# A change to a kernel

A Trainium2 kernel in raw Bass. Each change is traced through the code before it is run; then its result is given, and at the end why.

## The inputs

From the reference program:

~~~python
kernel_name = 'mk_sandwich_d1_jaxref_r4_07a4d1'
_drawn_inputs = setup_inputs
def setup_inputs(seed: int=0):
    np.random.seed(seed)
    _w = jnp.asarray
    def _L0_attn_setup():
        import jax, jax.numpy as jnp
        import numpy as np
        from jax import lax
        BLOCK_LEN = 128
        NEG_INF = -1000000000.0
        key = jax.random.key(seed)
        ks = jax.random.split(key, 8)
        N, L, Dm = (2, 2048, 1024)
        W, H, dh = (256, 16, 64)
        s = lambda fan: 1.0 / np.sqrt(fan)
        return {'inputs': jax.random.normal(ks[0], (N, L, Dm), jnp.float32), 'conv_w': jax.random.normal(ks[1], (3, Dm, 3 * W), jnp.float32) * s(3 * Dm), 'conv_b': jnp.zeros((3 * W,), jnp.float32), 'wq': jax.random.normal(ks[2], (W, H, dh), jnp.float32) * s(W), 'bq': jnp.zeros((H, dh), jnp.float32), 'wk': jax.random.normal(ks[3], (W, H, dh), jnp.float32) * s(W), 'bk': jnp.zeros((H, dh), jnp.float32), 'wv': jax.random.normal(ks[4], (W, H, dh), jnp.float32) * s(W), 'bv': jnp.zeros((H, dh), jnp.float32), 'wo': jax.random.normal(ks[5], (H, dh, W), jnp.float32) * s(H * dh), 'bo': jnp.zeros((W,), jnp.float32), 'proj_w': jax.random.normal(ks[6], (W, Dm), jnp.float32) * s(W), 'proj_b': jnp.zeros((Dm,), jnp.float32)}
    _L0_attn_in = _L0_attn_setup()
    def _L0_ffn_setup():
        import jax, jax.numpy as jnp
        import numpy as np
        LORA_R = 16
        SCALE = 16.0 / np.sqrt(16.0)
        NUM_EXPERTS = 4
        TOP_K = 2
        IN_F = 1024
        OUT_F = 1024
        key = jax.random.key(seed)
        k_x, k_a, k_b, k_r = jax.random.split(key, 4)
        x = jax.random.normal(k_x, (2, 512, IN_F), dtype=jnp.float32)
        A = jax.random.normal(k_a, (NUM_EXPERTS, LORA_R, IN_F), dtype=jnp.float32) * (1.0 / np.sqrt(IN_F))
        B = jax.random.normal(k_b, (NUM_EXPERTS, OUT_F, LORA_R), dtype=jnp.float32) * 0.02
        Wr = jax.random.normal(k_r, (NUM_EXPERTS, IN_F), dtype=jnp.float32) * 0.02
        return {'x': x, 'A': A, 'B': B, 'Wr': Wr}
    _L0_ffn_in = _L0_ffn_setup()
    _d = {'L0_attn_inputs': _L0_attn_in['inputs'], 'L0_attn_conv_w': _L0_attn_in['conv_w'], 'L0_attn_conv_b': _L0_attn_in['conv_b'], 'L0_attn_wq': _L0_attn_in['wq'], 'L0_attn_bq': _L0_attn_in['bq'], 'L0_attn_wk': _L0_attn_in['wk'], 'L0_attn_bk': _L0_attn_in['bk'], 'L0_attn_wv': _L0_attn_in['wv'], 'L0_attn_bv': _L0_attn_in['bv'], 'L0_attn_wo': _L0_attn_in['wo'], 'L0_attn_bo': _L0_attn_in['bo'], 'L0_attn_proj_w': _L0_attn_in['proj_w'], 'L0_attn_proj_b': _L0_attn_in['proj_b'], 'L0_ffn_A': _L0_ffn_in['A'], 'L0_ffn_B': _L0_ffn_in['B'], 'L0_ffn_Wr': _L0_ffn_in['Wr']}
    _x0 = _d['L0_attn_inputs']
    _d['L0_attn_inputs'] = jax.random.normal(jax.random.fold_in(jax.random.key(seed), 1), (4, 512, 1024), dtype=_x0.dtype)
    del _x0
    return _d
def setup_inputs(seed=0):
    import zlib
    import numpy as np
    out = dict(_drawn_inputs(seed))
    spreads = {'L0_attn_conv_b': (0.0, 0.1),
     'L0_attn_bq': (0.0, 0.1),
     'L0_attn_bk': (0.0, 0.1),
     'L0_attn_bv': (0.0, 0.1),
     'L0_attn_bo': (0.0, 0.1),
     'L0_attn_proj_b': (0.0, 0.1)}
    factors = {}
    for name, (base, spread) in spreads.items():
        noise = np.random.default_rng([zlib.crc32(name.encode()), seed]).standard_normal(out[name].shape)
        drawn = base * np.exp(spread * noise) if base else spread * noise
        out[name] = jnp.asarray(drawn.astype(out[name].dtype))
    for name, factor in factors.items():
        out[name] = (out[name] * factor).astype(out[name].dtype)
    return out
~~~

## The kernel

This version passes the check below. Parts that the changes do not touch are left out, as marked.

~~~python
import concourse.bass as bass
from concourse import mybir
from contextlib import ExitStack
F32 = mybir.dt.float32
I32 = mybir.dt.int32
F32R = mybir.dt.float32r
ALU = mybir.AluOpType
ACT = mybir.ActivationFunctionType
AX = mybir.AxisListType
P = 128
NB, L, D = 4, 512, 1024
TB = L // P
KD = D // P
W = 256
KW = W // P
NC = 3 * KW
C_ORDER = [4, 5, 0, 1, 2, 3]
TAPS = 3
FILT = 4
J_ORDER = [0, 3, 1, 2]
L2 = L // 2
H, DH = 16, 64
HP = H // 2
E, R = 4, 16
ER = E * R
# ... lines 26 to 30 left out
QK_SCALE = 1.0 / DH ** 0.5
NEG_INF = -1e9 / QK_SCALE
CHUNK = 512
# ... lines 34 to 41 stand in the diff
        self.sem, self.where, self.items, self.count = sem, where, [], 0
    def wait(self, *name):
        assert name in self.where, name
        self.items.append(("wait", name))
    def do(self, ins, *names):
        if names:
            self.count += 1
            for n in names:
                assert n not in self.where, n
                self.where[n] = (self.sem, self.count)
        self.items.append(("do", ins, self.sem if names else None, 1))
    def dma(self, out, in_, sem, counts, *names):
        counts[sem.name] = counts.get(sem.name, 0) + 16
        for n in names:
            self.where[n] = (sem, counts[sem.name])
        self.items.append(("do", lambda e: e.dma_start(out, in_), sem, 16))
    def emit(self, eng):
        seen = {}
        for item in self.items:
            if item[0] == "wait":
                sem, value = self.where[item[1]]
                if seen.get(sem.name, 0) < value:
                    eng.wait_ge(sem, value)
                    seen[sem.name] = value
# ... lines 66 to 69 left out
def build(nc, x, conv_w, wq, wk, wv, wo, proj_w, biases, proj_b, aw, b_t, out):
    with ExitStack() as ctx:
        def sb(name, shape, dt=F32):
            return ctx.enter_context(nc.sbuf_tensor(name, shape, dt))
        def sem(name):
            return ctx.enter_context(nc.semaphore(name))
        ident = sb("ident", [P, P])
        mask = sb("mask", [P, P])
        bias = sb("bias", [P, NC + 3 * HP + KW])
        conv_bias = lambda c: bias[:, c:c + 1]
        head_bias = lambda j, h: bias[:, NC + j * HP + h:NC + j * HP + h + 1]
        out_bias = lambda m: bias[:, NC + 3 * HP + m:NC + 3 * HP + m + 1]
# ... lines 82 to 90 stand in the diff
        f_lo = sb("f_lo", [P, KD, FILT, L2], F32R)
        c_hi = sb("c_hi", [P, NC, L], F32R)
        c_lo = sb("c_lo", [P, NC, L], F32R)
        q_t = sb("q_t", [P, L])
        k_t = sb("k_t", [P, L])
        v = sb("v", [P, TB, H * DH])
        prob = sb("prob", [P, 2, TB, P])
        prob_t = sb("prob_t", [P, 2, TB * P])
        top = sb("top", [P, 2, TB])
        ntop = sb("ntop", [P, 2, TB])
        total = sb("total", [P, 2, TB])
        rtotal = sb("rtotal", [P, 2, TB])
# ... lines 103 to 106 left out
        work = [sb(f"work{t}", [P, D]) for t in range(TB)]
        y = [v[:, t, :] for t in range(TB)]
        x3_t = prob_t[:, :, :].rearrange("p g (k n) -> p (g k) n", n=P)
        m12 = q_t[:, :].rearrange("p (j n) -> p j n", j=2)
# ... lines 111 to 116 stand in the diff
        stats = sb("stats", [P, TB, 2, nc.vector.BN_STATS_DIM])
        varh = sb("varh", [P, TB])
        newton = sb("newton", [P, TB])
        PR = 2
        logits = sb("logits", [P, PR, E])
        above = sb("above", [P, PR, E, E])
        tied = sb("tied", [P, PR, E, E])
        before = sb("before", [P, PR, E, E])
# ... lines 125 to 129 left out
        mid = sb("mid", [P, PR, ER])
        mid2 = sb("mid2", [P, PR, 2 * ER], F32R)
# ... lines 132 to 141 left out
        where, counts = {}, {}
        pe = Queue(sem("pe_steps"), where)
        act = Queue(sem("act_steps"), where)
# ... lines 145 to 152 stand in the diff
        s_small = sem("s_small")
        s_lora = sem("s_lora")
        links = [0]
# ... lines 156 to 161 left out
        def mm3(dst, w_h, w_l, m_h, m_l, start, stop, *names):
            mm(dst, w_h, m_h, start, False)
            mm(dst, w_h, m_l, False, False)
            mm(dst, w_l, m_h, False, stop, *names)
        uses = dict.fromkeys(banks_of, 0)
        def take(kind):
            n = uses[kind]
            uses[kind] = n + 1
            if n >= 2:
                pe.wait(kind + " read", n - 2)
            return n, banks_of[kind][n % 2]
# ... lines 173 to 175 left out
        summed = nc.dram_tensor("summed_filters", (NC, 2, HALVES, P, CHUNK), F32, kind="Internal").ap()
        def tap_half(tap, c, half):
            rows = slice(half * HALF * P, (half + 1) * HALF * P)
            return conv_w[tap, rows, c * P:(c + 1) * P].rearrange("(k p) n -> p k n", p=P)
        chunks = []
        def conv_chunk(b, c, j, half):
            if j == 0:
                parts = [(0, tap_half(0, c, half))]
            elif j == 3:
                parts = [(0, tap_half(2, c, half))]
            else:
                parts = [(0, summed[c, j - 1, half].rearrange("p (k n) -> p k n", k=HALF))] if b else []
# ... lines 188 to 192 left out
        def plan_chunks(order):
            for name in order:
# ... lines 195 to 200 left out
                    chunks.append((name, CHUNK, [(0, row_tile(proj_w, name[4], name[3] * 512, 512))]))
                elif kind == "qk":
                    chunks.append((name, CHUNK, [(j * KW * P, columns_of(w, name[2] * P, P)) for j, w in enumerate((wq, wk))]))
# ... lines 204 to 279 stand in the diff
            sp.dma(aw_sb[:, :, :], aw.rearrange("(k p) n -> p k n", p=P), s_small, counts, ("small",))
            for half in range(2):
                sp.dma(prob[half * ER:(half + 1) * ER, :, :, :].rearrange("p g t n -> p (g t n)"), b_t,
# ... lines 283 to 305 left out
        def inverse_std(norm, b, t0, n):
            mv, rr, nmr = norms[norm]
            ts = slice(t0, t0 + n)
            for t in range(t0, t0 + n):
                dve.wait("stats", norm, b, t, 1)
            for t in range(t0, t0 + n):
                (link if t == t0 + n - 1 else dve.do)(lambda e, t=t: e.bn_aggr(mv[:, t, :], stats[:, t, :, :]))
            r, h, u = rr[:, ts], varh[:, ts], newton[:, ts]
            link(lambda e: e.tensor_scalar(h, mv[:, ts, 1], EPS, 0.5, ALU.add, ALU.mult))
            link(lambda e: e.tensor_scalar(r.bitcast(I32), h.bitcast(I32), -0.5, GUESS, ALU.mult, ALU.add))
            for _ in range(NEWTON_STEPS):
                link(lambda e: e.tensor_tensor(u, r, r, ALU.mult))
                link(lambda e: e.tensor_tensor(u, u, h, ALU.mult))
                link(lambda e: e.scalar_tensor_tensor(out=r, in0=u, scalar=1.5, in1=r, op0=ALU.subtract, op1=ALU.mult))
            dve.do(lambda e: e.scalar_tensor_tensor(out=nmr[:, ts], in0=mv[:, ts, 0], scalar=-1.0, in1=r,
                                                    op0=ALU.mult, op1=ALU.mult), (norm, b, t0, "std"))
        def scale_row(norm, b, t0, t, dst, src, *names):
            _, rr, nmr = norms[norm]
            act.wait(norm, b, t0, "std")
            act.do(lambda e: e.activation(dst, src, ACT.Identity, bias=nmr[:, t:t + 1], scale=rr[:, t:t + 1]), *names)
        def row_stats(norm, b, t, halves):
            for i, half in enumerate(halves):
                dve.do(lambda e, i=i, half=half: e.bn_stats(stats[:, t, i, :], half), ("stats", norm, b, t, i))
        def load_x(b, t):
# ... lines 330 to 335 stand in the diff
                row_stats("ln1", b, t, [work[t][:, 0:512], work[t][:, 512:1024]])
            inverse_std("ln1", b, 0, TB)
            for t in range(TB):
                scale_row("ln1", b, 0, t, work[t][:, :], work[t][:, :], ("ln1", b, t))
        def turn_x(b, kt):
            i = kt % 2
            buf = v[:, 0, :].rearrange("p (j n) -> p j n", j=FILT) if b == 0 and i else filt[:, :, :]
            pe.wait("ident")
            n, dst = take("turn")
            for t in range(TB):
                pe.wait("ln1", b, t)
                names = [("x turned", b, kt)] if t == TB - 1 else []
                pe.do(lambda e, t=t: e.transpose(dst[:, t * P:(t + 1) * P], work[t][:, kt * P:(kt + 1) * P], ident[:, :]), *names)
            act.wait("x turned", b, kt)
            if b or kt >= 2:
                for j in range(FILT):
                    act.wait("filt", *back(KD, b, kt, 2), j)
            act.do(lambda e: e.activation(xt[i][:, 1:L + 1], dst[:, :], ACT.Copy), ("xt", b, kt), ("turn read", n))
# ... lines 354 to 360 stand in the diff
                    eng.wait("f lo", *back(KD, b, kt, 1))
# ... lines 362 to 367 stand in the diff
                act.wait("filt", b, kt, j)
            act.do(lambda e: e.activation(f_hi[:, kt, :, :], buf, ACT.Copy), ("f hi", b, kt))
            dve.wait("f hi", b, kt)
            dve.do(lambda e: e.tensor_tensor(f_lo[:, kt, :, :], buf, f_hi[:, kt, :, :].bitcast(F32), ALU.subtract),
                   ("f lo", b, kt))
        def back(size, b, i, by):
            return divmod(b * size + i - by, size)
        def conv(b, turn, slot):
            c, j, half = C_ORDER[turn], J_ORDER[slot // HALVES], slot % HALVES
            outer_bank, inner_bank = conv_banks[turn % 2]
            if slot == 0:
                if turn >= 2:
                    pe.wait("conv read", b, turn - 2)
                elif turn == 1:
                    drained("stream")
                elif b:
                    for g in range(2):
                        pe.wait("scores read", b - 1, HP - 1, g)
            acc = outer_bank[:, (j // 3) * L2:(j // 3 + 1) * L2] if j in (0, 3) else inner_bank[:, (j - 1) * L2:j * L2]
            k, wh, wl = use_chunk("conv", b, c, j, half)
            for i in range(HALF):
                kt = half * HALF + i
                pe.wait("f lo", b, kt)
                last = half == HALVES - 1 and i == HALF - 1
                names = [("chunk used", k)] if i == HALF - 1 else []
                names += [("conv", b, c)] if last and slot == SLOTS - 1 else []
                cols = slice(i * P, (i + 1) * P)
                mm3(acc, wh[:, cols], wl[:, cols], f_hi[:, kt, j, :], f_lo[:, kt, j, :], half == 0 and i == 0, last, *names)
# ... lines 396 to 432 stand in the diff
            dve.wait("hi of", *done)
            names = [done] + ([("stream read", n)] if n is not None else [])
            dve.do(lambda e: e.scalar_tensor_tensor(out=lo, in0=acc, scalar=bias_col, in1=hi.bitcast(F32),
                                                    op0=ALU.add, op1=ALU.subtract), *names)
        def project_v(b, n, t):
            if n == 0 and t == 0:
                pe.wait("conv read", b, NC - 2)
            u, acc = take("v")
            toks = slice(t * P, (t + 1) * P)
            for kt in range(KW):
                k, wh, wl = use_chunk("v", b, n, kt)
# ... lines 444 to 448 left out
            act.wait("v full", b, n, t)
            if b:
# ... lines 451 to 479 stand in the diff
            for g in range(2):
                rows = slice(g * DH, (g + 1) * DH)
                pe.wait("qk sb", b, h, 0)
                pe.wait("qk sb", b, h, 1)
                if h:
                    pe.wait("scores read", b, h - 1, g)
# ... lines 486 to 489 left out
            for g in range(2):
                dve.wait("scores", b, h, g)
                if h:
                    dve.wait("prob turned", b, h - 1, g)
                for t in range(TB):
                    dve.do(lambda e, g=g, t=t: e.tensor_tensor_reduce(
                        prob[:, g, t, :], score_banks[g][:, t * P:(t + 1) * P], mask[:, :], 1.0, NEG_INF * 4,
                        ALU.add, ALU.max, top[:, g, t:t + 1]), *([("scores read", b, h, g)] if t == TB - 1 else []))
# ... lines 498 to 518 stand in the diff
                pe.wait("prob", b, h, g)
                for t in range(TB):
                    pe.do(lambda e, g=g, t=t, dst=dst: e.transpose(dst[:, t * P:(t + 1) * P], prob[:, g, t, :], ident[:, :]),
                          *([("prob turned", b, h, g)] if t == TB - 1 else []))
                dve.wait("prob turned", b, h, g)
                if h:
                    dve.wait("pv part", b, h - 1, g)
                dve.do(lambda e, g=g, dst=dst: e.tensor_copy(prob_t[:, g, :], dst[:, :]), ("prob t", b, h, g), ("turn read", n))
        def attend(b, h):
            n, acc = take("stream")
            for g in range(2):
                pe.wait("prob t", b, h, g)
# ... lines 531 to 540 left out
        def project_wo(b, h):
            if h == 0:
                drained("side")
            k, wh, wl = use_chunk("wo", b, h)
            pe.wait("o", b, h)
            for m in range(KW):
                cols = slice(m * P, (m + 1) * P)
# ... lines 548 to 553 left out
        def load_residual(b, t):
            if b + 1 < NB:
                sp.wait("x turned", b + 1, KD - 1)
            sp.dma(work[t][:, :], x[b * TB + t], s_work[t], counts, ("residual", b, t))
        def project_out(b, t0, n):
            for t in (t0, t0 + 1):
                u, acc = take("side")
                toks = slice(t * P, (t + 1) * P)
                for kt in range(KW):
                    k, wh, wl = use_chunk("proj", b, t0, n, kt)
                    pe.wait("po", b, kt)
# ... lines 565 to 591 stand in the diff
                n, dst = take("turn")
                for i in range(4):
# ... lines 594 to 596 left out
                act.wait("x3 turned", b, t, half)
                if t:
                    act.wait("mid", b, t - 1)
                act.do(lambda e, half=half, dst=dst: e.activation(x3_t[:, half * 4:(half + 1) * 4, :],
                                                                  dst[:, :].rearrange("p (k n) -> p k n", n=P), ACT.Copy),
                       ("x3_t", b, t, half), ("turn read", n))
        def lora_mid2(b, t):
            i = t % PR
            n, acc = take("side")
            for kt in range(KD):
# ... lines 607 to 615 stand in the diff
            other = logits[:, :, :].rearrange("p t (o j) -> p t o j", o=1).broadcast_to(wide)
            spread = lambda a, n: a[:, :].rearrange("p (t o) -> p t o", o=1).broadcast_to([P, PR, n])
            dve.wait("logits", b, t0 + 1)
# ... lines 619 to 640 left out
        def turn_mid(b, t0):
            n, dst = take("turn")
            pe.wait("mid2", b, t0)
# ... lines 644 to 646 left out
            act.wait("mid turned", b, t0)
            act.do(lambda e: e.activation(mid_t[:, :, :], dst[:, 0:PR * P].rearrange("p (t n) -> p t n", n=P), ACT.Copy),
                   ("mid_t", b, t0), ("turn read", n))
        def lora_out(b, t):
            pe.wait("mid_t", b, t - t % PR)
            pe.wait("lora lo")
            accs = []
            for j in range(2):
                u, acc = take("side")
                accs.append((u, acc))
# ... lines 657 to 684 stand in the diff
        def chunk_order():
            names = []
# ... lines 687 to 705 left out
            names.extend(("proj", NB - 1, t0, n, kt) for t0 in (0, 2) for n in range(2) for kt in range(KW))
            return names
# ... lines 708 to 718 stand in the diff
        plan_chunks(order)
        number.update((name, k) for k, name in enumerate(order))
# ... lines 721 to 734 stand in the diff
        dve.wait("before", E - 1)
        pe.wait("small")
        for t in range(TB):
            sp.wait("x turned", 0, KD - 1)
            load_x(1, t)
        done = 0
        for b in range(NB):
            conv_chunks(b, done, ALL)
# ... lines 743 to 766 stand in the diff
            finish_wo(b)
            for t in range(TB):
                load_residual(b, t)
        b = NB - 1
        for t0 in (0, 2):
# ... lines 772 to 786 stand in the diff
            block.tensor(pe.emit)
            block.scalar(act.emit)
# ... lines 789 to 817 left out
~~~

## The check

Each version is built for the chip and then run in the instruction-level simulator with its race detector on. The run must end, and the outputs must be finite and agree with the reference within bounds. A version can fail by a data race, a semaphore race, a deadlock, NaN or inf, wrong values, a read of memory that it has not written, or a refusal by the build. The simulator fills memory that was never written with NaN and refuses most reads of bytes that still belong to an earlier tile. The race detector takes semaphore waits and drains, with what follows from them, as order. Queue order serves between TensorE's matmuls and transposes, except in the row-tile case below; on another engine it does not order a compute instruction's write after an earlier compute instruction's read, whatever the distance. It also counts as data races, when nothing orders them, two engines on one PSUM bank and 32-partition quadrant, reads included; two matmuls from different row tiles of one tiling mode into one bank and quadrant; and two Pool instructions in which different Q7 cores both read or both write the same 16 partitions, the cores being counted from each operand's start partition. A wait on an engine's compute instruction covers its earlier compute instructions. Most reads of SBUF or PSUM bytes last written under another tensor's name are refused, padding included.

## Change 1, to the kernel above

~~~diff
--- before.py
+++ after.py
@@ -34,8 +34,10 @@
 HALF = CHUNK // P
 HALVES = KD // HALF
 SLOTS = FILT * HALVES
-RAW_SLOTS, SPLIT_SLOTS = 4, 5
-LEAD = 3
+RING = 8
+SUM_LEAD = 1
+LOW_TURN = {True: 2, False: 3}
+LEAD = 4
 LAG = 3
 class Queue:
     def __init__(self, sem, where):
@@ -82,9 +84,9 @@
         projb = sb("projb", [P, D])
         aw_sb = sb("aw_sb", [P, KD, ER + E])
         lora_b = [sb(f"lora_b{i}", [P, D], F32R) for i in range(2)]
-        raw = [sb(f"raw{i}", [P, CHUNK]) for i in range(RAW_SLOTS)]
-        w_hi = [sb(f"w_hi{i}", [P, CHUNK], F32R) for i in range(SPLIT_SLOTS)]
-        w_lo = [sb(f"w_lo{i}", [P, CHUNK], F32R) for i in range(SPLIT_SLOTS)]
+        w_hi = [sb(f"w_hi{i}", [P, CHUNK], F32R) for i in range(RING)]
+        w_lo = [sb(f"w_lo{i}", [P, CHUNK], F32R) for i in range(RING)]
+        raw = [w[:, :].bitcast(F32) for w in w_lo]
         xt = [sb(f"xt{i}", [P, L + 2]) for i in range(2)]
         filt = sb("filt", [P, FILT, L2])
         f_hi = sb("f_hi", [P, KD, FILT, L2], F32R)
@@ -111,6 +113,8 @@
         m12_sums = k_t[:, :].rearrange("p (j n) -> p j n", j=2)
         conv_out = prob[:, 0, :, :].rearrange("p t n -> p (t n)")
         tap1, outer, inner = v[:, 1, :], v[:, 2, :], v[:, 3, :]
+        sums = [v[:, 0, :], filt[:, :, :].rearrange("p j n -> p (j n)")]
+        sums = [s[:, a:a + CHUNK] for s in sums for a in (0, CHUNK)]
         norms = {}
         for name in ("ln1", "ln2", "ln3", "ln4"):
             norms[name] = (sb(name + "_mv", [P, TB, 2]), sb(name + "_r", [P, TB]), sb(name + "_nmr", [P, TB]))
@@ -145,8 +149,8 @@
         dve = Queue(sem("dve_steps"), where)
         pool = Queue(sem("pool_steps"), where)
         sp = Queue(sem("sp_steps"), where)
-        s_raw = [sem(f"s_raw{i}") for i in range(RAW_SLOTS)]
-        s_store = [sem(f"s_store{i}") for i in range(RAW_SLOTS)]
+        s_raw = [sem(f"s_raw{i}") for i in range(RING)]
+        s_store = [sem(f"s_store{i}") for i in range(len(sums))]
         s_work = [sem(f"s_work{t}") for t in range(TB)]
         s_out = [sem(f"s_out{t}") for t in range(TB)]
         s_tap1 = sem("s_tap1")
@@ -204,76 +208,98 @@
                 elif kind == "wo":
                     chunks.append((name, KW * P, [(0, row_tile(wo, name[2], 0, KW * P))]))
         number = {}
-        loaded, split = [0], [0]
-        def free_raw(queue, k):
-            j = k - RAW_SLOTS
-            if j >= 0:
-                queue.wait("split hi", j)
-                queue.wait("split lo", j)
-                name = chunks[j][0]
-                if name[0] == "conv" and name[1] == 0:
-                    _, _, c, f, half = name
-                    queue.wait(*(("outer", c, half) if f in (0, 3) else ("summed stored", c, f, half)))
-        def load_chunks(upto):
-            while loaded[0] <= min(upto, len(chunks) - 1):
+        loaded, split, summed_upto, summing = [0], [0], [0], []
+        clock, pending = [0], []
+        def later(ticks, step):
+            pending.append((clock[0] + ticks, step))
+        def tick():
+            clock[0] += 1
+            due = [p for p in pending if p[0] <= clock[0]]
+            pending[:] = [p for p in pending if p[0] > clock[0]]
+            for _, step in due:
+                step()
+        def settle():
+            while pending:
+                tick()
+        def free_slot(queue, k):
+            if k >= RING:
+                queue.wait("chunk used", k - RING)
+        def load_chunks():
+            while loaded[0] < len(chunks) and (loaded[0] < RING or ("chunk used", loaded[0] - RING) in where):
                 k = loaded[0]
                 loaded[0] += 1
                 name, _, parts = chunks[k]
-                slot = raw[k % RAW_SLOTS]
                 if parts:
-                    free_raw(sp, k)
+                    free_slot(sp, k)
                     for at, src in parts:
                         kt, n = src.shape[1], src.shape[2]
-                        sp.dma(slot[:, at:at + kt * n].rearrange("p (k n) -> p k n", k=kt), src,
-                               s_raw[k % RAW_SLOTS], counts, ("raw", k))
-                if name[0] == "conv" and name[1] == 0:
-                    sum_filters(k, *name[2:])
+                        sp.dma(w_lo[k % RING][:, at:at + kt * n].rearrange("p (k n) -> p k n", k=kt), src.bitcast(F32R),
+                               s_raw[k % RING], counts, ("raw", k))
+                if name[:3] == ("conv", 0, name[2]) and name[3:] == (0, 0):
+                    load_tap1(name[2])
+        def load_tap1(c):
+            for h in range(HALVES):
+                if c != C_ORDER[0]:
+                    sp.wait("inner", C_ORDER[C_ORDER.index(c) - 1])
+                sp.dma(tap1[:, h * CHUNK:(h + 1) * CHUNK].rearrange("p (k n) -> p k n", k=HALF), tap_half(1, c, h),
+                       s_tap1, counts, ("tap1", c))
         def sum_filters(k, c, j, half):
-            slot = raw[k % RAW_SLOTS]
+            slot = raw[k % RING]
             cols = slice(half * CHUNK, (half + 1) * CHUNK)
-            if j == 0 and half == 0:
-                for h in range(HALVES):
-                    if c != C_ORDER[0]:
-                        sp.wait("inner", C_ORDER[C_ORDER.index(c) - 1])
-                    sp.dma(tap1[:, h * CHUNK:(h + 1) * CHUNK].rearrange("p (k n) -> p k n", k=HALF), tap_half(1, c, h),
-                           s_tap1, counts, ("tap1", c))
-            if j == 3:
-                k0 = number["conv", 0, c, 0, half]
-                dve.wait("raw", k0)
+            if j == 0:
                 dve.wait("raw", k)
-                dve.do(lambda e: e.tensor_tensor(outer[:, cols], raw[k0 % RAW_SLOTS][:, :], slot[:, :], ALU.add),
-                       ("outer", c, half))
+                dve.do(lambda e: e.tensor_copy(outer[:, cols], slot), ("kept", k))
+            elif j == 3:
+                dve.wait("raw", k)
+                dve.wait("kept", number["conv", 0, c, 0, half])
+                dve.do(lambda e: e.tensor_tensor(outer[:, cols], outer[:, cols], slot, ALU.add), ("outer", c, half), ("kept", k))
                 if half == HALVES - 1:
                     dve.wait("tap1", c)
                     dve.do(lambda e: e.tensor_scalar(inner, tap1, 0.5, None, ALU.mult), ("inner", c))
-            if j in (1, 2):
-                free_raw(dve, k)
+            else:
+                s = len(summing)
+                summing.append(k)
+                dst = sums[s % len(sums)]
+                if s >= len(sums):
+                    for reader in ("kept", "split lo"):
+                        dve.wait(reader, summing[s - len(sums)])
+                else:
+                    for kt in (KD - 2, KD - 1):
+                        dve.wait("f lo", 0, kt)
                 dve.wait("outer", c, half)
                 dve.wait("inner", c)
-                dve.do(lambda e: e.scalar_tensor_tensor(out=slot[:, :], in0=outer[:, cols], scalar=0.5, in1=inner[:, cols],
+                dve.do(lambda e: e.scalar_tensor_tensor(out=dst, in0=outer[:, cols], scalar=0.5, in1=inner[:, cols],
                                                         op0=ALU.mult, op1=ALU.add if j == 1 else ALU.subtract), ("raw", k))
                 sp.wait("raw", k)
-                sp.dma(summed[c, j - 1, half], slot[:, :], s_store[k % RAW_SLOTS], counts, ("summed stored", c, j, half))
+                sp.dma(summed[c, j - 1, half], dst, s_store[s % len(sums)], counts, ("kept", k))
         def split_chunks(upto):
+            load_chunks()
+            while summed_upto[0] <= min(upto + SUM_LEAD, len(chunks) - 1):
+                k = summed_upto[0]
+                summed_upto[0] += 1
+                if chunks[k][0][:2] == ("conv", 0):
+                    sum_filters(k, *chunks[k][0][2:])
             while split[0] <= min(upto, len(chunks) - 1):
                 k = split[0]
                 split[0] += 1
-                load_chunks(k + RAW_SLOTS - 1)
                 name, n, _ = chunks[k]
-                src, hi, lo = raw[k % RAW_SLOTS][:, 0:n], w_hi[k % SPLIT_SLOTS][:, 0:n], w_lo[k % SPLIT_SLOTS][:, 0:n]
-                low = dve if name[0] == "conv" and name[1] and k % 4 == 0 else pool
+                src = sums[summing.index(k) % len(sums)] if k in summing else raw[k % RING][:, 0:n]
+                hi, lo = w_hi[k % RING][:, 0:n], w_lo[k % RING][:, 0:n]
+                if k in summing:
+                    free_slot(act, k)
+                low = dve if k % LOW_TURN[name[0] == "conv"] == 0 else pool
                 act.wait("raw", k)
-                if k >= SPLIT_SLOTS:
-                    act.wait("chunk used", k - SPLIT_SLOTS)
                 act.do(lambda e, hi=hi, src=src: e.activation(hi, src, ACT.Copy), ("split hi", k))
                 low.wait("split hi", k)
+                if name[:2] == ("conv", 0) and k not in summing:
+                    low.wait("kept", k)
                 low.do(lambda e, lo=lo, hi=hi, src=src: e.tensor_tensor(lo, src, hi.bitcast(F32), ALU.subtract), ("split lo", k))
         def use_chunk(*name):
             k = number[name]
             split_chunks(k + LEAD)
             pe.wait("split hi", k)
             pe.wait("split lo", k)
-            return k, w_hi[k % SPLIT_SLOTS], w_lo[k % SPLIT_SLOTS]
+            return k, w_hi[k % RING], w_lo[k % RING]
         def setup():
             sp.dma(bias[:, :], biases, s_small, counts)
             sp.dma(projb[:, :], proj_b, s_small, counts)
@@ -330,6 +356,9 @@
             if b >= 2:
                 sp.wait("stored", b - 2, t)
             sp.dma(work[t][:, :], x[b * TB + t], s_work[t], counts, ("x", b, t))
+        def next_x(b, t):
+            if b + 2 < NB:
+                load_x(b + 2, t)
         def ln1(b):
             for t in range(TB):
                 dve.wait("x", b, t)
@@ -354,7 +383,7 @@
             d = [xt[i][:, a:a + L - 1:2] for a in range(4)]
             terms = [(0, 2, ALU.subtract), (1, 2, ALU.add), (2, 1, ALU.subtract), (1, 3, ALU.subtract)]
             for j, (p, q, op) in enumerate(terms):
-                eng = dve if b == 0 and j >= 2 else pool
+                eng = dve if j >= 2 else pool
                 eng.wait("xt", b, kt)
                 eng.wait("pad", i, L + 1)
                 if b and (b > 1 or kt):
@@ -362,6 +391,8 @@
                 elif b or kt >= 2:
                     eng.wait("f lo", *back(KD, b, kt, 2))
                 eng.do(lambda e, j=j, p=p, q=q, op=op: e.tensor_tensor(buf[:, j, :], d[p], d[q], op), ("filt", b, kt, j))
+        def split_x(b, kt):
+            buf = v[:, 0, :].rearrange("p (j n) -> p j n", j=FILT) if b == 0 and kt % 2 else filt[:, :, :]
             if b:
                 act.wait("conv", b - 1, C_ORDER[-1])
             for j in range(FILT):
@@ -396,37 +427,43 @@
             if slot == SLOTS - 1:
                 combine(b, turn, c, outer_bank, inner_bank)
         def combine(b, turn, c, outer_bank, inner_bank):
-            act.wait("conv", b, c)
-            if turn:
-                act.wait("m12 sums", b, C_ORDER[turn - 1], 1)
-            elif b:
-                act.wait("scores", b - 1, HP - 1, 1)
-            act.do(lambda e: e.activation(m12, inner_bank[:, :].rearrange("p (j n) -> p j n", j=2), ACT.Copy), ("m12", b, c))
-            if turn:
-                pool.wait("conv read", b, turn - 1)
-            pool.wait("m12", b, c)
-            for i, op in enumerate((ALU.add, ALU.subtract)):
-                pool.do(lambda e, i=i, op=op: e.tensor_tensor(m12_sums[:, i, :], m12[:, 0, :], m12[:, 1, :], op),
-                        ("m12 sums", b, c, i))
-            if turn:
-                dve.wait("c", b, C_ORDER[turn - 1])
-            elif b:
-                dve.wait("prob turned", b - 1, HP - 1, 1)
-            else:
-                dve.wait("lora lo")
-            dve.wait("small")
-            dve.wait("m12 sums", b, c, 0)
-            dve.do(lambda e: e.scalar_tensor_tensor(out=conv_out[:, 0:L:2], in0=outer_bank[:, 0:L2], scalar=conv_bias(c),
-                                                    in1=m12_sums[:, 0, :], op0=ALU.add, op1=ALU.add), ("even", b, c))
-            dve.wait("m12 sums", b, c, 1)
-            dve.do(lambda e: e.scalar_tensor_tensor(out=conv_out[:, 1:L:2], in0=m12_sums[:, 1, :], scalar=conv_bias(c),
-                                                    in1=outer_bank[:, L2:L], op0=ALU.add, op1=ALU.subtract), ("conv read", b, turn))
-            if b:
-                act.wait(*(("qk", b - 1, HP - 1) if c < 2 * KW else ("v full", b - 1, 1, TB - 1)))
-            act.wait("conv read", b, turn)
-            act.do(lambda e: e.activation(c_hi[:, c, :], conv_out, ACT.Copy), ("c hi", b, c))
-            dve.wait("c hi", b, c)
-            dve.do(lambda e: e.tensor_tensor(c_lo[:, c, :], conv_out, c_hi[:, c, :].bitcast(F32), ALU.subtract), ("c", b, c))
+            def out_of_psum():
+                act.wait("conv", b, c)
+                if turn:
+                    act.wait("m12 sums", b, C_ORDER[turn - 1], 1)
+                elif b:
+                    act.wait("scores", b - 1, HP - 1, 1)
+                act.do(lambda e: e.activation(m12, inner_bank[:, :].rearrange("p (j n) -> p j n", j=2), ACT.Copy), ("m12", b, c))
+                if turn:
+                    pool.wait("conv read", b, turn - 1)
+                pool.wait("m12", b, c)
+                for i, op in enumerate((ALU.add, ALU.subtract)):
+                    pool.do(lambda e, i=i, op=op: e.tensor_tensor(m12_sums[:, i, :], m12[:, 0, :], m12[:, 1, :], op),
+                            ("m12 sums", b, c, i))
+            def add_up():
+                if turn:
+                    dve.wait("c", b, C_ORDER[turn - 1])
+                elif b:
+                    dve.wait("prob turned", b - 1, HP - 1, 1)
+                else:
+                    dve.wait("lora lo")
+                dve.wait("small")
+                dve.wait("m12 sums", b, c, 0)
+                dve.do(lambda e: e.scalar_tensor_tensor(out=conv_out[:, 0:L:2], in0=outer_bank[:, 0:L2], scalar=conv_bias(c),
+                                                        in1=m12_sums[:, 0, :], op0=ALU.add, op1=ALU.add), ("even", b, c))
+                dve.wait("m12 sums", b, c, 1)
+                dve.do(lambda e: e.scalar_tensor_tensor(out=conv_out[:, 1:L:2], in0=m12_sums[:, 1, :], scalar=conv_bias(c),
+                                                        in1=outer_bank[:, L2:L], op0=ALU.add, op1=ALU.subtract), ("conv read", b, turn))
+            def split_up():
+                if b:
+                    act.wait(*(("qk", b - 1, HP - 1) if c < 2 * KW else ("v full", b - 1, 1, TB - 1)))
+                act.wait("conv read", b, turn)
+                act.do(lambda e: e.activation(c_hi[:, c, :], conv_out, ACT.Copy), ("c hi", b, c))
+                dve.wait("c hi", b, c)
+                dve.do(lambda e: e.tensor_tensor(c_lo[:, c, :], conv_out, c_hi[:, c, :].bitcast(F32), ALU.subtract), ("c", b, c))
+            later(1, out_of_psum)
+            later(2, add_up)
+            later(3, split_up)
         def split_out(n, acc, hi, lo, bias_col, ready, done):
             act.wait(*ready)
             act.do(lambda e: e.activation(hi, acc, ACT.Identity, bias=bias_col), ("hi of",) + done)
@@ -451,29 +488,28 @@
                 act.wait("moe out", b - 1, t)
             act.do(lambda e: e.activation(v[:, t, n * 512:(n + 1) * 512], acc[:, :], ACT.Copy),
                    ("v", b, n, t), ("v read", u))
-        def project_qk(b, h):
+        def project_qk(b, h, j):
             if h == 0:
                 pe.wait("conv read", b, NC - 1)
             k, wh, wl = use_chunk("qk", b, h)
-            for j, dst in enumerate((q_t, k_t)):
-                n, acc = take("stream")
-                for kt in range(KW):
-                    c = j * KW + kt
-                    pe.wait("c", b, c)
-                    cols = slice((j * KW + kt) * P, (j * KW + kt + 1) * P)
-                    names = [("qk part", b, h, j)] if kt == KW - 1 else []
-                    names += [("qk", b, h), ("chunk used", k)] if kt == KW - 1 and j == 1 else []
-                    mm3(acc[:, :], wh[:, cols], wl[:, cols], c_hi[:, c, :], c_lo[:, c, :], kt == 0, kt == KW - 1, *names)
-                eng = dve if j else act
-                eng.wait("qk part", b, h, j)
-                if h:
-                    eng.wait("scores", b, h - 1, 1)
-                if j:
-                    dve.do(lambda e, acc=acc: e.tensor_scalar(k_t[:, :], acc[:, :], head_bias(1, h), None, ALU.add),
-                           ("qk sb", b, h, 1), ("stream read", n))
-                else:
-                    act.do(lambda e, acc=acc: e.activation(q_t[:, :], acc[:, :], ACT.Identity, bias=head_bias(0, h)),
-                           ("qk sb", b, h, 0), ("stream read", n))
+            n, acc = take("stream")
+            for kt in range(KW):
+                c = j * KW + kt
+                pe.wait("c", b, c)
+                cols = slice((j * KW + kt) * P, (j * KW + kt + 1) * P)
+                names = [("qk part", b, h, j)] if kt == KW - 1 else []
+                names += [("qk", b, h), ("chunk used", k)] if kt == KW - 1 and j == 1 else []
+                mm3(acc[:, :], wh[:, cols], wl[:, cols], c_hi[:, c, :], c_lo[:, c, :], kt == 0, kt == KW - 1, *names)
+            eng = dve if j else act
+            eng.wait("qk part", b, h, j)
+            if h:
+                eng.wait("scores", b, h - 1, 1)
+            if j:
+                dve.do(lambda e: e.tensor_scalar(k_t[:, :], acc[:, :], head_bias(1, h), None, ALU.add),
+                       ("qk sb", b, h, 1), ("stream read", n))
+            else:
+                act.do(lambda e: e.activation(q_t[:, :], acc[:, :], ACT.Identity, bias=head_bias(0, h)),
+                       ("qk sb", b, h, 0), ("stream read", n))
         def scores(b, h):
             if h == 0:
                 drained("v")
@@ -498,21 +534,20 @@
                 dve.wait("scores read", b, h, g)
                 dve.do(lambda e, g=g: e.tensor_scalar(ntop[:, g, :], top[:, g, :], -QK_SCALE, None, ALU.mult),
                        ("ntop", b, h, g))
-                act.wait("ntop", b, h, g)
-                for t in range(TB):
-                    act.do(lambda e, g=g, t=t: e.activation(prob[:, g, t, :], prob[:, g, t, :], ACT.Exp,
-                                                            bias=ntop[:, g, t:t + 1], scale=QK_SCALE,
-                                                            accum_out=total[:, g, t:t + 1]),
-                           *([("exp", b, h, g)] if t == TB - 1 else []))
-        def probabilities(b, h):
-            for g in range(2):
-                dve.wait("exp", b, h, g)
-                dve.do(lambda e, g=g: e.reciprocal(rtotal[:, g, :], total[:, g, :]), ("rtotal", b, h, g))
-                pool.wait("rtotal", b, h, g)
-                pool.do(lambda e, g=g: e.tensor_tensor(
-                    prob[:, g, :, :], prob[:, g, :, :],
-                    rtotal[:, g, :].rearrange("p (t o) -> p t o", o=1).broadcast_to([P, TB, P]), ALU.mult),
-                    ("prob", b, h, g))
+        def probabilities(b, h, g):
+            act.wait("ntop", b, h, g)
+            for t in range(TB):
+                act.do(lambda e, t=t: e.activation(prob[:, g, t, :], prob[:, g, t, :], ACT.Exp,
+                                                   bias=ntop[:, g, t:t + 1], scale=QK_SCALE,
+                                                   accum_out=total[:, g, t:t + 1]),
+                       *([("exp", b, h, g)] if t == TB - 1 else []))
+            dve.wait("exp", b, h, g)
+            dve.do(lambda e: e.reciprocal(rtotal[:, g, :], total[:, g, :]), ("rtotal", b, h, g))
+            pool.wait("rtotal", b, h, g)
+            pool.do(lambda e: e.tensor_tensor(
+                prob[:, g, :, :], prob[:, g, :, :],
+                rtotal[:, g, :].rearrange("p (t o) -> p t o", o=1).broadcast_to([P, TB, P]), ALU.mult),
+                ("prob", b, h, g))
         def turn_prob(b, h):
             for g in range(2):
                 n, dst = take("turn")
@@ -565,27 +600,33 @@
                     names = [("proj", b, t, n)] if kt == KW - 1 else []
                     names += [("chunk used", k)] if t == t0 + 1 else []
                     mm3(acc[:, :], po_hi[:, kt, toks], po_lo[:, kt, toks], wh[:, :], wl[:, :], kt == 0, kt == KW - 1, *names)
-                dve.wait("proj", b, t, n)
-                dve.wait("pv", b, HP - 1)
-                half = y[t][:, n * 512:(n + 1) * 512]
-                dve.do(lambda e, half=half, acc=acc: e.tensor_tensor(half, acc[:, :], projb[:, n * 512:(n + 1) * 512], ALU.add),
-                       ("attn out", b, t, n), ("side read", u))
-                dve.wait("attn out", b, t, n)
-                dve.do(lambda e, half=half, t=t: e.bn_stats(stats[:, t, n, :], half), ("stats", "ln2", b, t, n))
+                add_proj_bias(b, t, n, u, acc)
+        def add_proj_bias(b, t, n, u, acc):
+            dve.wait("proj", b, t, n)
+            dve.wait("pv", b, HP - 1)
+            half = y[t][:, n * 512:(n + 1) * 512]
+            dve.do(lambda e: e.tensor_tensor(half, acc[:, :], projb[:, n * 512:(n + 1) * 512], ALU.add),
+                   ("attn out", b, t, n), ("side read", u))
+            dve.wait("attn out", b, t, n)
+            dve.do(lambda e: e.bn_stats(stats[:, t, n, :], half), ("stats", "ln2", b, t, n))
         def add_norm2(b, t0):
             inverse_std("ln2", b, t0, PR)
-            for t in (t0, t0 + 1):
-                scale_row("ln2", b, t0, t, y[t], y[t], ("ln2", b, t))
-                pool.wait("residual", b, t)
-                pool.wait("ln2", b, t)
-                pool.do(lambda e, t=t: e.tensor_tensor(work[t][:, :], work[t][:, :], y[t], ALU.add), ("x1", b, t))
+            def add_up():
+                for t in (t0, t0 + 1):
+                    scale_row("ln2", b, t0, t, y[t], y[t], ("ln2", b, t))
+                    pool.wait("residual", b, t)
+                    pool.wait("ln2", b, t)
+                    pool.do(lambda e, t=t: e.tensor_tensor(work[t][:, :], work[t][:, :], y[t], ALU.add), ("x1", b, t))
+            later(1, add_up)
         def norm3(b, t0):
             for t in (t0, t0 + 1):
                 dve.wait("x1", b, t)
                 row_stats("ln3", b, t, [work[t][:, 0:512], work[t][:, 512:1024]])
             inverse_std("ln3", b, t0, PR)
-            for t in (t0, t0 + 1):
-                scale_row("ln3", b, t0, t, y[t], work[t][:, :], ("ln3", b, t))
+            def scale():
+                for t in (t0, t0 + 1):
+                    scale_row("ln3", b, t0, t, y[t], work[t][:, :], ("ln3", b, t))
+            later(3, scale)
         def lora_mid(b, t):
             pe.wait("ln3", b, t)
             for half in range(2):
@@ -607,9 +648,11 @@
                 pe.wait("x3_t", b, t, kt // 4)
                 mm(acc[:, 0:ER + E], x3_t[:, kt, :], aw_sb[:, kt, :], kt == 0, kt == KD - 1,
                    *([("mid", b, t)] if kt == KD - 1 else []))
-            dve.wait("mid", b, t)
-            dve.do(lambda e: e.tensor_copy(mid[:, i, :], acc[:, 0:ER]))
-            dve.do(lambda e: e.tensor_copy(logits[:, i, :], acc[:, ER:ER + E]), ("logits", b, t), ("side read", n))
+            def out_of_psum():
+                dve.wait("mid", b, t)
+                dve.do(lambda e: e.tensor_copy(mid[:, i, :], acc[:, 0:ER]))
+                dve.do(lambda e: e.tensor_copy(logits[:, i, :], acc[:, ER:ER + E]), ("logits", b, t), ("side read", n))
+            later(1, out_of_psum)
         def gates(b, t0):
             wide = [P, PR, E, E]
             own = logits[:, :, :].rearrange("p t (i o) -> p t i o", o=1).broadcast_to(wide)
@@ -657,28 +700,36 @@
                 cols = slice(j * 512, (j + 1) * 512)
                 mm(acc[:, :], mid_t[:, t % PR, :], lora_b[0][:, cols], True, False)
                 mm(acc[:, :], mid_t[:, t % PR, :], lora_b[1][:, cols], False, True, ("delta", b, t, j))
-            for j, (u, acc) in enumerate(accs):
-                dve.wait("delta", b, t, j)
-                dve.do(lambda e, j=j, acc=acc: e.bn_stats(stats[:, t, j, :], acc[:, :]), ("stats", "ln4", b, t, j))
-            inverse_std("ln4", b, t, 1)
-            for j, (u, acc) in enumerate(accs):
-                scale_row("ln4", b, t, t, y[t][:, j * 512:(j + 1) * 512], acc[:, :], ("ln4", b, t, j), ("side read", u))
-            pool.wait("ln4", b, t, 1)
-            pool.do(lambda e: e.tensor_tensor(work[t][:, :], work[t][:, :], y[t], ALU.add), ("moe out", b, t))
-            sp.wait("moe out", b, t)
-            sp.dma(out[b * TB + t], work[t][:, :], s_out[t], counts, ("stored", b, t))
+            def measure():
+                for j, (u, acc) in enumerate(accs):
+                    dve.wait("delta", b, t, j)
+                    dve.do(lambda e, j=j, acc=acc: e.bn_stats(stats[:, t, j, :], acc[:, :]), ("stats", "ln4", b, t, j))
+                inverse_std("ln4", b, t, 1)
+            def scale():
+                for j, (u, acc) in enumerate(accs):
+                    scale_row("ln4", b, t, t, y[t][:, j * 512:(j + 1) * 512], acc[:, :], ("ln4", b, t, j), ("side read", u))
+                pool.wait("ln4", b, t, 1)
+                pool.do(lambda e: e.tensor_tensor(work[t][:, :], work[t][:, :], y[t], ALU.add), ("moe out", b, t))
+                later(2, store)
+            def store():
+                sp.wait("moe out", b, t)
+                sp.dma(out[b * TB + t], work[t][:, :], s_out[t], counts, ("stored", b, t))
+            measure()
+            later(2, scale)
+        SIDE = [
+            (9, project_out, 0, 0), (10, project_out, 0, 1), (11, add_norm2, 0),
+            (12, project_out, 2, 0), (13, project_out, 2, 1), (14, add_norm2, 2),
+            (16, norm3, 0), (19, norm3, 2),
+            (21, lora_mid, 0), (22, lora_mid2, 0), (23, lora_mid, 1), (24, lora_mid2, 1),
+            (25, lora_mid, 2), (26, gates, 0), (27, lora_mid2, 2), (28, lora_mid, 3), (29, turn_mid, 0), (30, lora_mid2, 3),
+            (31, lora_out, 0), (32, gates, 2), (34, lora_out, 1), (35, turn_mid, 2),
+            (37, lora_out, 2), (40, lora_out, 3),
+            (37, next_x, 0), (40, next_x, 1), (43, next_x, 2), (46, next_x, 3),
+        ]
         def side(b):
             plan = {}
-            for i, t0 in enumerate((0, 2)):
-                steps = [
-                    (9 + 3 * i, project_out, (b, t0, 0)), (10 + 3 * i, project_out, (b, t0, 1)),
-                    (11 + 3 * i, add_norm2, (b, t0)), (15 + 3 * i, norm3, (b, t0)),
-                    (20 + 8 * i, lora_mid, (b, t0)), (21 + 8 * i, lora_mid2, (b, t0)),
-                    (22 + 8 * i, lora_mid, (b, t0 + 1)), (23 + 8 * i, lora_mid2, (b, t0 + 1)), (23 + 8 * i, gates, (b, t0)),
-                    (27 + 8 * i, turn_mid, (b, t0)), (28 + 8 * i, lora_out, (b, t0)), (31 + 8 * i, lora_out, (b, t0 + 1)),
-                ]
-                for s, f, args in steps:
-                    plan.setdefault(s, []).append((f, args))
+            for s, f, *args in SIDE:
+                plan.setdefault(s, []).append((f, (b, *args)))
             return plan
         FILL = {HP: 3, HP + 1: 2, HP + 2: 3}
         ALL = NC * SLOTS
@@ -708,11 +759,8 @@
         def conv_chunks(b, a, z):
             plan = side(b - 1) if b else {}
             for s in range(a, z):
+                tick()
                 conv(b, s // SLOTS, s % SLOTS)
-                if b and s == 41:
-                    if b + 1 < NB:
-                        for t in range(TB):
-                            load_x(b + 1, t)
                 for f, args in plan.get(s, []):
                     f(*args)
         order = chunk_order()
@@ -721,14 +769,17 @@
         for t in range(TB):
             load_x(0, t)
         constants()
-        load_chunks(2)
+        load_chunks()
         setup()
         ln1(0)
         act.wait("small")
         for kt in range(KD):
             turn_x(0, kt)
+            if kt:
+                split_x(0, kt - 1)
             if kt == 0:
                 split_chunks(1)
+        split_x(0, KD - 1)
         lora_weights()
         dve.wait("small")
         dve.wait("mask")
@@ -743,24 +794,31 @@
             done = 0
             for n in range(2):
                 for t in range(TB):
+                    tick()
                     project_v(b, n, t)
                 if n == 0 and b + 1 < NB:
                     ln1(b + 1)
+            settle()
             for i in range(HP + LAG):
                 if 2 <= i < HP + 2:
                     turn_prob(b, i - 2)
+                if 1 <= i <= HP and b + 1 < NB:
+                    split_x(b + 1, i - 1)
                 if i >= LAG:
                     project_wo(b, i - LAG)
                 if 1 <= i <= HP:
                     scores(b, i - 1)
+                    probabilities(b, i - 1, 0)
+                if i < HP:
+                    project_qk(b, i, 0)
+                if 1 <= i <= HP:
+                    probabilities(b, i - 1, 1)
+                if i < HP:
+                    project_qk(b, i, 1)
                 if 2 <= i < HP + 2:
                     attend(b, i - 2)
-                if 1 <= i <= HP:
-                    probabilities(b, i - 1)
-                if i < HP:
-                    project_qk(b, i)
-                    if b + 1 < NB:
-                        turn_x(b + 1, i)
+                if i < HP and b + 1 < NB:
+                    turn_x(b + 1, i)
                 if b + 1 < NB and i in FILL:
                     conv_chunks(b + 1, done, done + FILL[i])
                     done += FILL[i]
@@ -772,15 +830,19 @@
             project_out(b, t0, 0)
             project_out(b, t0, 1)
             add_norm2(b, t0)
+            settle()
         for t0 in (0, 2):
             norm3(b, t0)
+            settle()
             for t in (t0, t0 + 1):
                 lora_mid(b, t)
                 lora_mid2(b, t)
+            settle()
             gates(b, t0)
             turn_mid(b, t0)
             for t in (t0, t0 + 1):
                 lora_out(b, t)
+                settle()
         for t in range(TB):
             sp.wait("stored", b, t)
         with nc.Block() as block:
~~~

### Trace

1. Hunks in order.
 - Constants: 4 raw and 5 split slots become RING = 8, plus SUM_LEAD, LOW_TURN, and LEAD = 4.
 - Buffers: `raw` becomes a F32 view of `w_lo`; `sums` is four 512-column views, two on `v[:, 0, :]` and two on `filt`.
 - Semaphores: eight `s_raw`, four `s_store`.
 - Chunk pipeline: `load_chunks`, `load_tap1`, `sum_filters`, `split_chunks`, and the `later`/`tick`/`settle` clock.
 - `turn_x` loses its tail to `split_x`; filter differences 2 and 3 go to DVE for every batch.
 - `combine`, `add_norm2`, `norm3`, `lora_mid2` and `lora_out` defer parts of themselves.
 - `project_qk` is per j, `probabilities` per g; the SIDE table, main loop and tail change.

2. Space. Removed: raw, 4 × 2 KiB = 8 KiB. Added: 3 more w_hi and 3 more w_lo, 12 KiB. Net growth is 4 KiB per partition. Several allocations are left out, so the total cannot be formed.

3. Semaphores: 4 s_raw + 4 s_store become 8 + 4.

4. Do bytes change tensor name? `raw` is a bitcast of `w_lo[k % RING]`, so load, split read and split write share one handle. `src.bitcast(F32R)` keeps the DMA's two dtypes equal, so no cast is asked of an SP queue. `sums` are views of `v` and `filt`, whose own names are used.

5. In-place split: `lo = src - hi`, with `src` at the same bytes as `lo`. Input and output have the same pattern, and a two-source operation has no 2-port mode. For batch 0, `low.wait("kept", k)` puts the outer-copy reader first. ACT reads `src` into `hi`, and `low` waits "split hi". For summed chunks `src` is `sums[...]` and `lo` is the ring slot; ACT waits "chunk used" k-8, and `low` follows ACT. This closes.

6. Ring loading. `load_chunks` runs while `("chunk used", loaded - 8) in where`. At `use_chunk` k, `split_chunks(k+4)` needs raw k+4; its predecessor k-4 is already used and named, since every earlier use was issued. `sum_filters` reaches k+5, predecessor k-3, also named. For qk, the name arrives at j == 1: at j == 0 of k all earlier chunks are complete. But wo and qk interleave: `project_qk(b,i,0)` uses k and `project_qk(b,i,1)` uses the same number, with no other `use_chunk` between. For proj, "chunk used" is issued at t0+1 inside the one call. Conv issues it each slot. `split_chunks(1)` and the first load cover 8.

7. Is a wait ever on a name absent from `where`? `Queue.wait` asserts. `sum_filters` for j=1, half 0 is chunk 4 with J_ORDER [0,3,1,2]: chunks are j0h0, j0h1, j3h0, j3h1, j1h0, j1h1, j2h0, j2h1. "tap1" for c is loaded when j == 0, half == 0 is loaded. For turn 1 that is chunk 8, loaded once "chunk used" 0 is named, which is at `use_chunk` 1. There `sp.wait("inner", C_ORDER[0])` asserts unless chunk 3 has been summed. At `use_chunk` 0, `split_chunks(4)` sums up to 5, so chunk 3 is done. Chunk 16 loads at k=9, when sums have reached 13; chunk 11 is past. This closes.

8. `dve.wait("f lo", 0, 6 and 7)` happens when the first summed chunks, 4 and 5, are reached. `split_chunks(1)` inside the kt loop sums to 2, so chunk 4 waits until conv starts, after `split_x(0, 7)`. Names exist. The lines after `lora_weights` issue nothing shown to call split.

9. Slots of `sums`: s = 0..3 for chunks 4,5,6,7; s=4 is chunk 12, reusing s=0. It waits "kept" 4 and "split lo" 4. "split lo" 4 was issued at `use_chunk` 0. Sum of chunk 12 is called at `use_chunk` 7, where the split goes to 11. The named entries exist. "split lo" implies "split hi", so both readers are covered, and the store is covered by "kept". In `split_chunks`, `src` for chunk k in `summing` uses its index mod 4; chunk 4's split at `use_chunk` 0 is index 0.

10. Deadlock in the batch-0 order? DVE program order: the `low` operation on DVE waits ACT's split, which waits "raw" k from DVE issued earlier (sums run ahead of splits) or DMA. ACT waits "chunk used" k-8, an earlier PE step. Chunk 4 at k<8 waits for none. `free_slot` on SP waits PE in order; the `sp.wait("raw", k)` stores precede. SP waits "inner" of turn 0 while DVE "inner" waits "tap1" already loaded. No cycle appears.

11. When does the `sums` area, `v[:,0]` and `filt`, get other owners? `filt` is next written by `turn_x(1, 0)`, at i = 0 of batch 0's attention; `v[:,0]` by `project_v(0, ...)`. Last summed chunks are c=3's, chunks 44..47, s = 20..23, using slots 0..3.
 - `v[:,0]` readers: ACT split hi and low 44/45, and the summed stores. Old code had no such use of `v[:, 0, :]` this late. The v writer is ACT, waiting "v full", a PE step after `pe.wait("conv read", b, NC - 2)`; every conv matmul before it waited "split lo", so the split readers are ordered. The DRAM stores of chunks 44 and 45 have no wait by name in that chain: "kept" 44 is waited on only by a later reuse, s=24, which does not exist.
 - The batch-1 conv loads of `summed[...]` might wait. Question: does anything between need "kept"? `load_chunks` for `b = 1` calls `free_slot` on "chunk used" and no longer waits on the store.

12. Test the old code's DRAM ordering. There, `free_raw` waited "summed stored" on SP before every reuse of a raw slot that had held a summed chunk, so all stores were covered before the batch-1 reads. Now the batch-1 load of `summed[c, j-1, half]` is issued by SP after `sp.wait("raw", k)` and the store, but queue order is not completion. For early chunks the reuse waits "kept" on DVE, and chunk use later implies it. For chunks 44..47, s = 20..23, no step in the printed code waits "kept": `low.wait("kept", k)` is restricted to `k not in summing`.

13. Do left-out lines close it? Lines 188 to 192, from the end of `conv_chunk` to `plan_chunks`, only help to build the plan; lines 444 to 448 are the v matmuls, preceding `act.wait("v full", b, n, t)` and, under `if b:`, "moe out". For b = 0 the v write of `v[:, 0, 0:512]` follows "v full" (0,0,0) alone. A queue semaphore with increments of 16 on `s_store[0]` is waited only by name. Of a DMA's own semaphore counts, only the full one shows that all its data has landed, per the Trainium skill's DMA page. So `v[:, 0, 0:512]` is overwritten by ACT with no wait on that count after the read by the store of chunk 44.

14. Same for `filt`: chunks 46 and 47 are read by their stores from slots 2 and 3, and `turn_x(1, 0)` writes `buf = filt` with no wait on their counts. With `b and (b > 1 or kt)` false, the branch `elif b or kt >= 2` waits "f lo" of `back(KD, 1, 0, 2)` = (0, 6), which concerns batch 0's filters only. No "kept" wait there either. Pool writes j = 0, 1 and DVE j = 2, 3.

15. Other places. In `combine`, the ticks of the `project_v` loop name the last "conv read" and "c", before `settle()`; `project_v` t=0 asserts "conv read" of turn 4, whose `add_up` fires within turn 5. "conv read" for turn 5 is named by a tick of the `project_v` loop. `turn_x`'s names move before `split_x`; `filt` waits "f lo" (b, kt-1), issued by `split_x` at i = kt, earlier in the iteration. SIDE: `norm3` 0 at 16 needs "x1" from 11+1, fired at the tick of 12; `norm3` 2 at 19 needs "x1" from 14+1, fired at the tick of 15. `lora_out` at 31 follows `turn_mid` at 29; measure and scale precede the reuse of "side read" at 34. The waits named here close.

16. Forecast: asserts and deadlock seem to hold. The final summed stores, which read `v[:, 0, :]` and `filt`, have no wait on their own counts before those bytes are rewritten, nor before batch 1 reads the DRAM filters. The detector takes order from waits and drains, with what follows from them; if nothing of that covers the stores, a data race is expected on any schedule.

Verdict before the run: it fails with a data race (chance of passing: 8 in 100).

### Result

The version was refused by the build.

~~~text
ValueError: only gpsimd can initiate dmas that cast (dtypes that differ, or float32r to float32r), but attempted to cast in_=AP(tensor=DRamTensorHandle(name='conv_w', shape=VecI64([3, 1024, 768]), dtype=dt.float32r, base_partition=0, manual_sbuf_range=None, manual_base_name=None, donated_from=None), offset=512, ap=[[768, 128], [98304, 4], [1, 128]], const_val=None, runtime_checks=(), dep_tracking_offset=None) to out=AP(tensor=SBTensorHandle(name='w_lo0', shape=VecI64([128, 512]), dtype=dt.float32r, base_partition=0, manual_sbuf_range=None, manual_base_name=None, donated_from=None), offset=0, ap=[[512, 128], [128, 4], [1, 128]], const_val=None, runtime_checks=(), dep_tracking_offset=None)
  line 877, in kernel: build(nc, out=out, **aps)
  line 853, in build: block.sync(sp.emit)
  line 69, in emit: ins = item[1](eng)
  line 59, in <lambda>: self.items.append(("do", lambda e: e.dma_start(out, in_), sem, 16))
~~~

## Why change 1 failed

Another version passed the same check. Against the failing version (the hunks that bear on the fault; 7 others are left out):

~~~diff
--- before.py
+++ after.py
@@ -84,9 +84,9 @@
         projb = sb("projb", [P, D])
         aw_sb = sb("aw_sb", [P, KD, ER + E])
         lora_b = [sb(f"lora_b{i}", [P, D], F32R) for i in range(2)]
-        w_hi = [sb(f"w_hi{i}", [P, CHUNK], F32R) for i in range(RING)]
-        w_lo = [sb(f"w_lo{i}", [P, CHUNK], F32R) for i in range(RING)]
-        raw = [w[:, :].bitcast(F32) for w in w_lo]
+        raw_slots = [sb(f"raw{i}", [P, CHUNK]) for i in range(RAW_SLOTS)]
+        w_hi = [sb(f"w_hi{i}", [P, CHUNK], F32R) for i in range(SPLIT_SLOTS)]
+        w_lo = [sb(f"w_lo{i}", [P, CHUNK], F32R) for i in range(SPLIT_SLOTS)]
         xt = [sb(f"xt{i}", [P, L + 2]) for i in range(2)]
         filt = sb("filt", [P, FILT, L2])
         f_hi = sb("f_hi", [P, KD, FILT, L2], F32R)
@@ -221,38 +222,50 @@
         def settle():
             while pending:
                 tick()
-        def free_slot(queue, k):
-            if k >= RING:
-                queue.wait("chunk used", k - RING)
         def load_chunks():
-            while loaded[0] < len(chunks) and (loaded[0] < RING or ("chunk used", loaded[0] - RING) in where):
+            while loaded[0] < len(chunks):
                 k = loaded[0]
-                loaded[0] += 1
                 name, _, parts = chunks[k]
                 if parts:
-                    free_slot(sp, k)
+                    n = len(in_raw)
+                    last = in_raw[n - RAW_SLOTS] if n >= RAW_SLOTS else None
+                    if last is not None and ("split lo", last) not in where:
+                        break
+                    if name[:2] == ("conv", 0) and name[3:] == (0, 0) and not tap1_free(name[2]):
+                        break
+                    if last is not None:
+                        sp.wait("split hi", last)
+                        sp.wait("split lo", last)
+                        if chunks[last][0][:2] == ("conv", 0):
+                            sp.wait("kept", last)
+                    in_raw.append(k)
+                    slot = raw[k] = raw_slots[n % RAW_SLOTS]
                     for at, src in parts:
-                        kt, n = src.shape[1], src.shape[2]
-                        sp.dma(w_lo[k % RING][:, at:at + kt * n].rearrange("p (k n) -> p k n", k=kt), src.bitcast(F32R),
-                               s_raw[k % RING], counts, ("raw", k))
-                if name[:3] == ("conv", 0, name[2]) and name[3:] == (0, 0):
+                        kt, cols = src.shape[1], src.shape[2]
+                        sp.dma(slot[:, at:at + kt * cols].rearrange("p (k n) -> p k n", k=kt), src,
+                               s_raw[n % RAW_SLOTS], counts, ("raw", k))
+                loaded[0] += 1
+                if name[:2] == ("conv", 0) and name[3:] == (0, 0):
                     load_tap1(name[2])
+        def tap1_free(c):
+            return c == C_ORDER[0] or ("inner", C_ORDER[C_ORDER.index(c) - 1]) in where
         def load_tap1(c):
+            if c != C_ORDER[0]:
+                sp.wait("inner", C_ORDER[C_ORDER.index(c) - 1])
             for h in range(HALVES):
-                if c != C_ORDER[0]:
-                    sp.wait("inner", C_ORDER[C_ORDER.index(c) - 1])
                 sp.dma(tap1[:, h * CHUNK:(h + 1) * CHUNK].rearrange("p (k n) -> p k n", k=HALF), tap_half(1, c, h),
                        s_tap1, counts, ("tap1", c))
         def sum_filters(k, c, j, half):
-            slot = raw[k % RING]
             cols = slice(half * CHUNK, (half + 1) * CHUNK)
             if j == 0:
                 dve.wait("raw", k)
-                dve.do(lambda e: e.tensor_copy(outer[:, cols], slot), ("kept", k))
+                if summing:
+                    dve.wait("raw", summing[-1])
+                dve.do(lambda e: e.tensor_copy(outer[:, cols], raw[k][:, :]), ("kept", k))
             elif j == 3:
                 dve.wait("raw", k)
                 dve.wait("kept", number["conv", 0, c, 0, half])
-                dve.do(lambda e: e.tensor_tensor(outer[:, cols], outer[:, cols], slot, ALU.add), ("outer", c, half), ("kept", k))
+                dve.do(lambda e: e.tensor_tensor(outer[:, cols], outer[:, cols], raw[k][:, :], ALU.add), ("outer", c, half), ("kept", k))
                 if half == HALVES - 1:
                     dve.wait("tap1", c)
                     dve.do(lambda e: e.tensor_scalar(inner, tap1, 0.5, None, ALU.mult), ("inner", c))
~~~

In `load_chunks` the version issues `sp.dma(w_lo[k % RING][:, at:at + kt * n]..., src.bitcast(F32R), ...)`. The destination `w_lo` is allocated as F32R, and the bitcast makes the source F32R too. The queue is `sp`, emitted by `block.sync(sp.emit)`.

The deciding rule is in the message: only gpsimd may start DMAs that cast, "dtypes that differ, or float32r to float32r". The Trainium skill's DMA page agrees: a float32r source is read as float32, so a float32r destination always casts, and casting is for SWDGE only. Equal labels on both sides therefore do not avoid the cast.

The instruction named is a load of `conv_w` into `w_lo0` at offset 0. Its source offset of 512 is `c * P` with c = 4 at tap 0 and half 0, since `C_ORDER[0]` is 4. It is thus chunk 0, and the refusal comes while `emit` replays the SP queue.

The repair allocates `raw_slots = [sb(f"raw{i}", [P, CHUNK]) ...]`, F32 by default, and loads `src` unchanged into `slot`. Both sides are then F32, so nothing casts on SP. Rounding to F32R is left to the split, so this cures the fault. The kernel before the change loaded F32 `raw` slots the same way.

On a chip. The build refuses this version, so no program exists and nothing reaches a chip.

The trace in hindsight. Step 4 went wrong: "`src.bitcast(F32R)` keeps the DMA's two dtypes equal, so no cast is asked of an SP queue." It assumed that a cast needs two different dtypes. The F32R of `w_lo`, the new `src.bitcast(F32R)` and the call on `sp` are all printed, and the DMA page's cast row states the exception for float32r.

The race claimed in steps 11 to 16 was not reached in this version, because the build stopped first. "A data race is expected on any schedule" is therefore not tested by this run. The passing version's added `sp.wait("kept", last)` takes `last` from `in_raw`, which holds only chunks loaded by DMA. It therefore adds no wait for the summed stores of chunks 44 to 47. That version passed, but 7 of its hunks are left out, and whether one of them orders those stores is not shown, so for the failing version the claim stays open.

Step 16 also ranked a race above a refusal that precedes any run.

To carry over. When a change makes an SP or ACT DMA write a float32r tile, treat it as a casting DMA even if the source is bitcast to float32r, and check which engine issues it.
